# A change to a kernel

A Trainium2 kernel in raw Bass. Each change is traced through the code before it is run; then its result is given, and at the end why.

## The inputs

From the reference program:

~~~python
kernel_name = 'mk_conv_seq_d1_conv_nchw512_dae8b6'
_drawn_inputs = setup_inputs
def setup_inputs(seed: int = 0):
    np.random.seed(seed)
    _w = jnp.asarray
    def _rec_inputs():
        import jax
        import jax.numpy as jnp
        _gk = jax.random.key(seed)
        x = 7.22e-05 + 1 * jax.random.normal(jax.random.fold_in(_gk, 1), (16, 512, 32, 32), jnp.float32)
        return x
    x = _rec_inputs()
    def _L0_conv_setup():
        import jax, jax.numpy as jnp
        import numpy as np
        N_HEADS = 8
        key = jax.random.key(seed)
        k1, k2, k3 = jax.random.split(key, 3)
        B, C, H, W = (16, 512, 32, 32)
        x = jax.random.normal(k1, (B, C, H, W), dtype=jnp.float32)
        w_qkv = jax.random.normal(k2, (C, 3 * C), dtype=jnp.float32) * C ** (-0.5)
        b_qkv = jnp.zeros((3 * C,), dtype=jnp.float32)
        w_proj = jax.random.normal(k3, (C, C), dtype=jnp.float32) * C ** (-0.5)
        b_proj = jnp.zeros((C,), dtype=jnp.float32)
        return {'x': x, 'w_qkv': w_qkv, 'b_qkv': b_qkv, 'w_proj': w_proj, 'b_proj': b_proj}
    _L0_conv_all = _L0_conv_setup()
    _L0_conv_in = {k: v for k, v in _L0_conv_all.items() if k in ('w_qkv', 'b_qkv', 'w_proj', 'b_proj', )}
    del _L0_conv_all
    return {
        "x": x,
        "L0_conv_w_qkv": _L0_conv_in["w_qkv"],
        "L0_conv_b_qkv": _L0_conv_in["b_qkv"],
        "L0_conv_w_proj": _L0_conv_in["w_proj"],
        "L0_conv_b_proj": _L0_conv_in["b_proj"],
    }
def setup_inputs(seed=0):
    import zlib
    import numpy as np
    out = dict(_drawn_inputs(seed))
    spreads = {'L0_conv_b_qkv': (0.0, 0.1), 'L0_conv_b_proj': (0.0, 0.1)}
    factors = {}
    for name, (base, spread) in spreads.items():
        noise = np.random.default_rng([zlib.crc32(name.encode()), seed]).standard_normal(out[name].shape)
        drawn = base * np.exp(spread * noise) if base else spread * noise
        out[name] = jnp.asarray(drawn.astype(out[name].dtype))
    for name, factor in factors.items():
        out[name] = (out[name] * factor).astype(out[name].dtype)
    return out
~~~

## The kernel

This version passes the check below. Parts that the changes do not touch are left out, as marked.

~~~python
import concourse.bass as bass
from concourse import mybir
from contextlib import ExitStack
def attention_kernel(nc, x, w_qkv, b_qkv, w_proj, b_proj, out):
    f32, f32r = mybir.dt.float32, mybir.dt.float32r
    ACT = mybir.ActivationFunctionType
    ALU = mybir.AluOpType
    AXX = mybir.AxisListType.X
    P = 128
    BATCH, C, S = x.shape
    HEADS = 8
    D = C // HEADS
    SCALE = float(D) ** -0.5
    KT = C // P
    NH = 2
    HALF = S // NH
    IT = S // P
    UNITS = HEADS * IT
    HALVES = HEADS * NH
    RING = 3
    XRING = 4
    CHUNKS = KT * NH
    MOVES = 5
    TERMS = [(k, i, j) for k in range(KT) for i, j in ((0, 0), (0, 1), (1, 0))]
    NT = len(TERMS)
    GROUP = {0: ("v", 3), 6: ("out", -8), 8: ("out", -7), 14: ("out", -6), 16: ("out", -5),
             22: ("v", 4), 24: ("v", 5), 30: ("v", 6), 32: ("v", 7),
             38: ("out", -4), 40: ("out", -3), 46: ("out", -2), 48: ("out", -1),
             54: ("v", 8), 56: ("v", 9), 62: ("v", 10)}
    for head in range(HEADS):
# ... lines 31 to 37 stand in the diff
    X_SPLIT = {44 + c: c for c in range(CHUNKS)}
    X_LOAD = {c + (40 if c < XRING else 42): c for c in range(CHUNKS)}
    X_POOL = [c for c in range(CHUNKS) if c % KT < 2]
# ... lines 41 to 47 stand in the diff
    def tile_of(t, b, g):
        n, m = g // KT, g % KT
        return t[b, m * P:(m + 1) * P, n * HALF:(n + 1) * HALF]
    def cols(n):
        return slice(n * HALF, (n + 1) * HALF)
    class Body:
        def __init__(self, b, first=False, final=False, drain=False):
            self.b, self.first, self.drain = b, first, drain
            self.before, self.now, self.ahead = not first, not drain, not final and not drain
        def on(self, i, per):
            return self.before if i < 0 else self.now if i < per else self.ahead
        def at(self, per, i):
            return per * self.b + i if per * self.b + i > 0 else None
        def slot(self, unit, e):
            sums = (unit + 2) // 4
            return 2 * unit + e + (max(1, sums) if self.first and unit >= 0 else sums)
        def sum_slot(self, half):
            return 0 if self.drain else self.slot(4 * half + 5, 1) + 1
# ... lines 66 to 72 stand in the diff
    def bodies(body):
        for b in range(BATCH + 1):
            body(Body(b, first=b == 0, final=b == BATCH - 1, drain=b == BATCH))
    ctx = ExitStack()
    with ctx:
        def sb(name, shape, dt=f32):
            return ctx.enter_context(nc.sbuf_tensor(name, shape, dt))
        def sem(name):
            return ctx.enter_context(nc.semaphore(name))
        def dram(name, shape):
            return nc.dram_tensor(name, shape, f32, kind="Internal").ap()
        wq_d = dram("wq_d", [HEADS, P, 2, KT, P])
        wv_d = dram("wv_d", [2, P, 2, KT, 4 * D])
# ... lines 86 to 89 left out
        wv = sb("wv", [P, 2, KT, 4 * D], f32r)
        wp = [sb(f"wp_{s}", [P, KT, C], f32r) for s in "hl"]
        xs = [sb(f"x_{s}", [P, KT, S], f32r) for s in "hl"]
        v_hl = sb("v_hl", [P, IT, 6, P], f32r)
# ... lines 94 to 105 left out
        ring = [sb(f"ring{i}", [P, HALF]) for i in range(XRING)]
        stage = [sb(f"stage{i}", [P, HALF]) for i in range(2)]
        tmp = sb("tmp", [P, NH, HALF])
        rinv = sb("rinv", [P, NH, HALF])
# ... lines 110 to 112 left out
        s64 = [sb(f"s64_{i}", [D, 8]) for i in range(NH)]
        r64 = [sb(f"r64_{i}", [D, 8]) for i in range(NH)]
        nm = sb("nm", [P, IT], f32r)
        bqk = sb("bqk", [P, HEADS])
        bv = sb("bv", [P, KT])
        bp = sb("bp", [P, KT])
        W = 3 * C
# ... lines 120 to 129 stand in the diff
        ps_o = ctx.enter_context(nc.psum_tensor("ps_o", [P, HALF], f32))
# ... lines 131 to 144 stand in the diff
        wv_loaded = sem("wv_loaded")
        x_loaded = [sem(f"x_loaded{i}") for i in range(XRING)]
        x_high = sem("x_high")
        x_low = [sem(f"x_low{i}") for i in range(2)]
        qk_done = sem("qk_done")
        h_done = sem("h_done")
        l_done = sem("l_done")
        moved = [sem(f"moved{i}") for i in range(2)]
        q2_filled = [sem(f"q2_filled{i}") for i in range(NH)]
        s1_done = sem("s1_done")
        max_done = sem("max_done")
        max_stored = [sem(f"max_stored{i}") for i in range(NH)]
        max_loaded = [sem(f"max_loaded{i}") for i in range(NH)]
# ... lines 158 to 164 left out
        s64_loaded = [sem(f"s64_loaded{i}") for i in range(NH)]
        recip_done = sem("recip_done")
        recip_stored = [sem(f"recip_stored{i}") for i in range(NH)]
# ... lines 168 to 172 left out
        v_done = sem("v_done")
        vh_done = sem("vh_done")
        vl_done = sem("vl_done")
        osh_done = sem("osh_done")
        osl_done = sem("osl_done")
        prod_done = sem("prod_done")
# ... lines 179 to 194 stand in the diff
        def half_rows(half):
            at = half // 2 % 2 * D
            return slice(at, at + D), slice(D - at, P - at)
        block = ctx.enter_context(nc.Block())
        @block.sync
        def _(sp):
            def move_head(head):
                i = head % 2
                for dst, src in ((k1[i][0:D, :], qk_h[D:P, :]), (q1[i][0:D, :], qk_h[0:D, :]),
                                 (k1[i][D:P, :], qk_h[D:P, :]), (q1[i][D:P, :], qk_l[0:D, :]),
                                 (k2[i][D:P, :], qk_l[D:P, :])):
                    sp.dma_start(dst.bitcast(f32), src.bitcast(f32)).then_inc(moved[i], 16)
            def fill_q2(head, n):
                sp.dma_start(q2[D:P, cols(n)].bitcast(f32), q1[head % 2][0:D, cols(n)].bitcast(f32)
# ... lines 209 to 212 left out
            def load_max(n):
                sp.dma_start(q2[0:1, cols(n)].bitcast(f32), max_d[n:n + 1, :]).then_inc(max_loaded[n], 16)
            def load_wq(head):
# ... lines 216 to 242 stand in the diff
            for a in range(2):
                sp.dma_start(bv[a * D:(a + 1) * D, :], bvv[a, 2 * D:3 * D, :],
# ... lines 245 to 269 stand in the diff
                    h, u = divmod(U, IT)
                    if u == 0 and B.now:
                        if (v := at(SLOTS, B.slot(U - 1, 1) + 1)) is not None:
                            sp.wait_ge(st_done, v)
                        else:
                            sp.wait_ge(l_done, QK0)
                        if B.on(h + 1, HEADS):
                            move_head(h + 1)
                        fill_q2(h, 1)
                    if u == 2 and B.now:
                        sp.wait_ge(max_done, at(UNITS, 8 * h + 8))
                        store_max(1)
                    if u == 3 and B.now:
                        sp.wait_ge(max_stored[1], at(16 * HEADS, 16 * (h + 1)))
                        load_max(1)
# ... lines 285 to 290 stand in the diff
                    if u == 6 and B.on(h + 1, HEADS):
                        sp.wait_ge(max_done, at(UNITS, 8 * (h + 1) + 4))
                        store_max(0)
                    if u == 7 and B.on(h + 1, HEADS):
                        sp.wait_ge(max_stored[0], at(16 * HEADS, 16 * (h + 2)))
                        load_max(0)
                    if U % 4 == 2 and B.on(half := (U - 6) // 4, HALVES):
                        n, (rows, _) = half % 2, half_rows(half)
# ... lines 299 to 301 left out
                    if U % 4 == 3 and B.on(half := (U - 7) // 4, HALVES):
                        n = half % 2
                        sp.wait_ge(row_stored[n], at(16 * HEADS, 16 * (half // 2 + 1)))
                        sp.dma_start(s64[n][:], sum_d[n].rearrange("(p c) -> p c", p=D)).then_inc(s64_loaded[n], 16)
                    if U % 4 == 1 and B.on(half := (U - 9) // 4, HALVES):
                        n = half % 2
                        sp.wait_ge(recip_done, at(HALVES, half + 1))
                        sp.dma_start(rinv_d[n].rearrange("(p c) -> p c", p=D), r64[n][:]).then_inc(recip_stored[n], 16)
                    if U % 4 == 2 and B.on(half := (U - 10) // 4, HALVES):
                        n = half % 2
                        rows, _ = half_rows(half)
# ... lines 313 to 321 stand in the diff
                    if U in X_LOAD and B.ahead:
                        c = X_LOAD[U]
                        if c >= XRING:
                            i = (c - XRING) % KT // 2
                            sp.wait_ge(x_low[i], at(KT, KT + (c - XRING) // KT * 2 + (c - XRING) % 2 + 1))
                        elif c == 0:
                            sp.wait_ge(x_low[1], at(KT, KT))
                        sp.dma_start(ring[c % XRING][:], x_chunk(b + 1, c)).then_inc(x_loaded[c % XRING], 16)
# ... lines 330 to 340 left out
        def _(pe):
            def product(bank, left, right, terms):
                for e in terms:
                    k, i, j = TERMS[e]
                    mm = nc.tensor.matmul(bank[:], left(i, k), right(j, k), start=e == 0, stop=e == NT - 1)
                return mm
            def project_qk(bank, head, n, terms):
                return product(bank, lambda i, k: wq[head % 2][:, i, k, :],
                               lambda j, k: xs[j][:, k, cols(n)], terms)
            def project_out(bank, g, terms):
# ... lines 351 to 395 stand in the diff
                held = None if B.first else ("out", -9) if B.drain else ("v", 2)
                for U in range(UNITS):
                    h, u = divmod(U, IT)
                    n, i = u // 4, h % 2
                    if B.now:
                        if u % 4 == 0:
                            pe.wait_ge(q2_filled[n], at(16 * HEADS, 16 * (h + 1)))
                            pe.wait_ge(max_loaded[n], at(16 * HEADS, 16 * (h + 1)))
                        if u == IT - 1 and B.on(h + 2, HEADS):
                            pe.wait_ge(l_done, at(2 * HEADS, 2 * (h + 2) + 2))
                        for e in range(2):
# ... lines 407 to 411 left out
                            nc.tensor.matmul(st[slot % RING][:], k2[i][:, keys], q2[:, cols(n)],
                                             start=False, stop=True).then_inc(st_done, 1)
                    if B.on(event := U + MAX0, UNITS):
                        head, it = divmod(event, IT)
                        if it == 0:
                            pe.wait_ge(moved[head % 2], at(16 * MOVES * HEADS // 2, 16 * MOVES * (head // 2 + 1)))
                        pe.wait_ge(max_done, at(UNITS, event))
                        first_scores(head, it).then_inc(s1_done, 1)
                    kind, i, e = B.group(U)
# ... lines 421 to 426 stand in the diff
                            pe.wait_ge(out_ready, at(8, held[1] + 1))
                    part = range(e * NT // 2, (e + 1) * NT // 2)
# ... lines 429 to 435 stand in the diff
                        mm = project_qk(ps_g, head, n, part)
                        if e == 1:
# ... lines 438 to 445 stand in the diff
                        if e == 0 and i % 4 == 0:
                            pe.wait_ge(osl_done, at(8, i + 4))
                        mm = project_out(ps_g, i + 8, part)
                        if e == 1:
# ... lines 450 to 455 stand in the diff
                        pe.wait_ge(accl_done, at(HALVES, half + 1))
                        nc.tensor.matmul(st[slot % RING][:], ones[:], acc_h[:], start=True, stop=False)
                        nc.tensor.matmul(st[slot % RING][:], ones[:], acc_l[:], start=False, stop=True
                                         ).then_inc(st_done, 1)
                    if B.on(unit := U - 1, UNITS):
                        head, pair = unit // IT % HEADS, unit % 4
                        if head % 4 == 0 and unit % IT < 4:
                            pe.wait_ge(vl_done, at(8, head + pair + 1))
                        if pair == 0 and (v := at(HALVES, unit // 4)) is not None:
                            pe.wait_ge(half_done, v)
                        for e in range(2):
                            slot = unit % 2 * 2 + e
                            values = v_hl[:, 2 * pair + e, V_SLOT[head], :]
                            pe.wait_ge(pl_done, at(2 * UNITS, 2 * unit + e + 1))
                            nc.tensor.matmul(ps_o[:], values, p_h[:, slot, :],
                                             start=pair == 0 and e == 0, stop=False)
                            mm = nc.tensor.matmul(ps_o[:], values, p_l[:, slot, :],
                                                  start=False, stop=pair == 3 and e == 1)
                        mm.then_inc(pv_done, 1)
            bodies(body)
        @block.scalar
        def _(act):
            def qk_high(head, n, bank):
                nc.scalar.activation(qk_h[:, cols(n)], bank[:], ACT.Identity,
                                     bias=bqk[:, head % HEADS:head % HEADS + 1], scale=1.0).then_inc(h_done, 1)
            def v_high(i, bank):
                nc.scalar.activation(v_place(i)[:, :, :, 0:D], bank[:].rearrange("p (j a d) -> p j a d", j=2, a=4),
                                     ACT.Copy).then_inc(vh_done, 1)
            def split_x(c, src):
# ... lines 485 to 510 stand in the diff
                    h, u = divmod(U, IT)
                    if U % 4 == 1 and B.on(half := (U - 5) // 4, HALVES):
                        rows, other = half_rows(half)
                        act.wait_ge(pv_done, at(UNITS, 4 * half + 4))
# ... lines 515 to 526 stand in the diff
                            act.wait_ge(st_done, at(SLOTS, slot + 1))
                            if (v := at(2 * UNITS, 2 * (U - 2) + e + 1)) is not None:
                                act.wait_ge(acc_done, v)
                                act.wait_ge(pl_done, v)
                            nc.scalar.activation(p[:, to, :], st[slot % RING][:], ACT.Exp)
                            if e == 0 and (v := at(UNITS, U - 1)) is not None:
                                act.wait_ge(pv_done, v)
                            nc.scalar.activation(p_h[:, to, :], st[slot % RING][:], ACT.Exp).then_inc(st_free, 1)
                    kind, i, e = B.group(U)
                    if kind == "qk" and e == 1:
                        head, n = divmod(i, 2)
                        act.wait_ge(qk_done, at(16, i + 1))
                        if n == 0:
                            act.wait_ge(moved[(head - 1) % 2],
                                        at(16 * MOVES * HEADS // 2, 16 * MOVES * ((head - 1) // 2 + 1)))
                        qk_high(head, n, ps_g)
                    if kind == "v" and e == 1:
                        act.wait_ge(v_done, at(8, i + 1))
# ... lines 545 to 550 stand in the diff
                    if U % 4 == 1 and B.on(half := (U - 5) // 4, HALVES):
                        slot, (rows, _) = B.sum_slot(half), half_rows(half)
# ... lines 553 to 558 stand in the diff
                        if (n, k) == (1, 0):
                            act.wait_ge(prod_done, at(8, KT - 8))
                        nc.scalar.copy(os_h[:, k, :], o[:, k, cols(n)]).then_inc(osh_done, 1)
            bodies(body)
        @block.vector
        def _(dve):
            def qk_low(head, n, bank):
                nc.vector.scalar_tensor_tensor(out=qk_l[:, cols(n)], in0=bank[:],
                                               scalar=bqk[:, head % HEADS:head % HEADS + 1],
                                               in1=qk_h[:, cols(n)].bitcast(f32),
                                               op0=ALU.add, op1=ALU.subtract).then_inc(l_done, 1)
            def v_low(i, bank):
                v = v_place(i)
                nc.vector.tensor_tensor(v[:, :, :, D:P], bank[:].rearrange("p (j a d) -> p j a d", j=2, a=4),
                                        v[:, :, :, 0:D].bitcast(f32), ALU.subtract).then_inc(vl_done, 1)
            def add_probs(B, unit, e):
                probs = p[:, unit % 2 * 2 + e, :]
                dve.wait_ge(st_free, B.at(SLOTS, B.slot(unit, e) + 1))
                if unit % 4 == 0 and e == 0:
                    if (v := B.at(HALVES, unit // 4)) is not None:
                        dve.wait_ge(accl_done, v)
                    nc.vector.tensor_copy(acc[:], probs).then_inc(acc_done, 1)
                else:
                    dve.wait_ge(acc_done, B.at(2 * UNITS, 2 * unit + e))
                    nc.vector.tensor_tensor(acc[:], acc[:], probs, ALU.add).then_inc(acc_done, 1)
            def maximum(it):
                nc.vector.tensor_reduce(nm[:, it:it + 1], s1[:], AXX, ALU.max, negate=True).then_inc(max_done, 1)
            nc.vector.memset(ones[:].bitcast(f32), 1.0)
# ... lines 587 to 618 stand in the diff
                    h, u = divmod(U, IT)
                    if U % 4 == 1 and B.on(half := (U - 5) // 4, HALVES):
                        rows, _ = half_rows(half)
                        dve.wait_ge(acch_done, at(HALVES, half + 1))
                        nc.vector.tensor_tensor(acc_l[:], acc[:], acc_h[:].bitcast(f32), ALU.subtract
                                                ).then_inc(accl_done, 1)
                        dve.wait_ge(half_moved, at(HALVES, half + 1))
                        nc.vector.tensor_tensor(tmp[rows, half % 2, :], ps_o[rows, :], tmp[rows, half % 2, :],
                                                ALU.add).then_inc(half_done, 1)
                    if B.on(unit := U - 1, UNITS):
                        add_probs(B, unit, 0)
                    if B.on(event := U + MAX0, UNITS):
# ... lines 631 to 637 stand in the diff
                    if U % 4 == 0 and B.on(half := (U - 8) // 4, HALVES):
# ... lines 639 to 644 stand in the diff
                        qk_low(i // 2, i % 2, ps_g)
                    if kind == "v" and e == 1:
                        dve.wait_ge(vh_done, at(8, i + 1))
                        v_low(i, ps_g)
                    if kind == "out" and e == 1:
                        g = i + 8
                        dve.wait_ge(prod_done, at(8, i + 1))
                        dve.wait_ge(res_loaded[g % 2], at(16 * KT, 16 * (g // 2 + 1) - 16 * KT))
# ... lines 653 to 664 stand in the diff
            def split_x(c, src):
                k, n = c % KT, c // KT
                nc.gpsimd.tensor_tensor(xs[1][:, k, cols(n)], src, xs[0][:, k, cols(n)].bitcast(f32),
                                        ALU.subtract).then_inc(x_low[k // 2], 1)
# ... lines 669 to 674 stand in the diff
                    if B.now:
                        for e in range(2):
                            to = U % 2 * 2 + e
                            pool.wait_ge(st_free, at(SLOTS, B.slot(U, e) + 1))
                            if e == 0 and (v := at(UNITS, U - 1)) is not None:
                                pool.wait_ge(pv_done, v)
                            nc.gpsimd.tensor_tensor(p_l[:, to, :], p[:, to, :], p_h[:, to, :].bitcast(f32),
                                                    ALU.subtract).then_inc(pl_done, 1)
                    if U % 16 in (3, 7) and B.on(pair := (U - 19) // 16, KT):
                        n = U % 16 // 4
                        pool.wait_ge(half_done, at(HALVES, 4 * pair + 2 + n + 1))
                        for odd in range(2):
                            pool.wait_ge(rinv_loaded[2 * odd + n], at(16 * KT, 16 * (pair + 1)))
# ... lines 688 to 719 left out
~~~

## The check

Each version is built for the chip and then run in the instruction-level simulator with its race detector on. The run must end, and the outputs must be finite and agree with the reference within bounds. A version can fail by a data race, a semaphore race, a deadlock, NaN or inf, wrong values, a read of memory that it has not written, or a refusal by the build. The simulator fills memory that was never written with NaN and refuses most reads of bytes that still belong to an earlier tile. The race detector takes semaphore waits and drains, with what follows from them, as order. Queue order serves between TensorE's matmuls and transposes, except in the row-tile case below; on another engine it does not order a compute instruction's write after an earlier compute instruction's read, whatever the distance. It also counts as data races, when nothing orders them, two engines on one PSUM bank and 32-partition quadrant, reads included; two matmuls from different row tiles of one tiling mode into one bank and quadrant; and two Pool instructions in which different Q7 cores both read or both write the same 16 partitions, the cores being counted from each operand's start partition. A wait on an engine's compute instruction covers its earlier compute instructions. Most reads of SBUF or PSUM bytes last written under another tensor's name are refused, padding included.

## Change 1, to the kernel above

~~~diff
--- before.py
+++ after.py
@@ -31,7 +31,7 @@
         for n in range(NH):
             GROUP[8 * head + 2 + 2 * n] = ("qk", 2 * (head + 2) + n)
     PER_BATCH = {"qk": 16, "v": 8, "out": 8}
-    QK0, V0, MAX0 = 4, 3, 6
+    QK0, V0, MAX0 = 4, 4, 6
     V_HEADS = [0, 1, 2, 3, 6, 7, 4, 5]
     V_SLOT = [2, 3, 4, 5, 2, 3, 0, 1]
     V_FROM = (2, 0)
@@ -41,7 +41,9 @@
     OS_SPLIT = {1: (0, 0), 2: (0, 1), 3: (0, 2), 4: (0, 3), 18: (1, 0), 19: (1, 1), 20: (1, 2), 21: (1, 3)}
     RES_LOAD = {3: (0, 1), 11: (2,), 12: (3,), 35: (4,), 36: (5,), 43: (6,), 44: (7,)}
     OUT_STORE = {8: 0, 10: 1, 16: 2, 18: 3, 40: 4, 42: 5, 48: 6, 50: 7}
-    W_PARTS = 5
+    QK_PARTS, V_PARTS = 2, 3
+    WP_SPLIT = {13 + k: k for k in range(KT)}
+    BIAS_SUM, BIAS_ADD = 14, 16
     def x_chunk(b, c):
         k, n = c % KT, c // KT
         return x[b, k * P:(k + 1) * P, n * HALF:(n + 1) * HALF]
@@ -66,7 +68,7 @@
         def group(self, unit):
             for e in range(2):
                 kind, i = GROUP.get(unit - e, (None, 0))
-                if kind and self.on(i, PER_BATCH[kind]):
+                if kind and self.on(i, PER_BATCH[kind]) and not (self.first and kind == "v" and i < V0):
                     return kind, i, e
             return None, 0, 0
     SLOTS = 2 * UNITS + HALVES
@@ -120,10 +122,19 @@
         o_flat = o[:].rearrange("p a b -> p (a b)")
         os_flat = os_hl[:].rearrange("p i a b -> p (i a b)")
         p_hl_flat = p_hl[:].rearrange("p i a b -> p (i a b)")
-        w_stage = [o_flat[:, k % 2 * W:(k % 2 + 1) * W].rearrange("p (h c) -> p h c", h=HEADS) for k in range(KT)]
-        w_split = [(os_flat, p_hl_flat)[k % 2] for k in range(KT)]
-        wp_stage = o_flat[:, 0:KT * C].rearrange("p (k n) -> p k n", k=KT)
-        x_stage = [p[:, c, :] for c in range(4)] + [t[:] for t in ring]
+        p_flat = p[:].rearrange("p a b -> p (a b)")
+        v_flat = v_hl[:].rearrange("p j s c -> p (j s c)")
+        wp_flat = [t[:].rearrange("p k c -> p (k c)") for t in wp]
+        QKW, VW = 2 * HEADS * P, 2 * C
+        w_stage = [t.rearrange("p (h c) -> p h c", h=HEADS)
+                   for t in (o_flat[:, 0:W], o_flat[:, W:2 * W], p_flat[:, 0:W], o_flat[:, 0:W])]
+        qk_split = [t.rearrange("p (s h c) -> p s h c", s=2, h=HEADS)
+                    for t in (v_flat[:, 0:QKW], p_hl_flat[:, 0:QKW], wp_flat[0], os_flat[:, 0:QKW])]
+        v_split = [t.rearrange("p (s h d) -> p s h d", s=2, h=HEADS)
+                   for t in (os_flat[:, QKW:QKW + VW], os_flat[:, QKW + VW:QKW + 2 * VW], wp_flat[1][:, 0:VW],
+                             wp_flat[1][:, VW:2 * VW])]
+        wp_stage = o_flat[:, W:W + KT * C].rearrange("p (k n) -> p k n", k=KT)
+        x_stage = [t[:] for t in ring] + [t[:, n, :] for t in (tmp, rinv) for n in range(NH)]
         X_FIRST = [k + n * KT for k in range(KT) for n in range(NH)]
         st = [ctx.enter_context(nc.psum_tensor(f"st{i}", [P, HALF], f32)) for i in range(RING)]
         s1 = ctx.enter_context(nc.psum_tensor("s1", [P, S], f32))
@@ -131,14 +142,20 @@
         acc = ctx.enter_context(nc.psum_tensor("acc", [P, HALF], f32))
         ps_g = ctx.enter_context(nc.psum_tensor("ps_g", [P, HALF], f32))
         qk_banks = [ps_o, acc, st[0], st[1]]
-        v_banks = [ps_g, st[2], ps_o]
+        v_banks = [ps_g, st[2], ps_o, acc]
         const_loaded = sem("const_loaded")
         x_staged = [sem(f"x_staged{c}") for c in range(CHUNKS)]
         w_loaded = [sem(f"w_loaded{k}") for k in range(KT)]
         wp_loaded = sem("wp_loaded")
-        w_high = sem("w_high")
-        w_low = sem("w_low")
-        w_stored = [sem(f"w_stored{i}") for i in range(2)]
+        wqk_high = sem("wqk_high")
+        wqk_low = sem("wqk_low")
+        wv_high = sem("wv_high")
+        wv_low = sem("wv_low")
+        wv_last = sem("wv_last")
+        wqk_stored = [sem(f"wqk_stored{k}") for k in range(KT)]
+        wv_stored = sem("wv_stored")
+        wp_high = sem("wp_high")
+        bias_summed = sem("bias_summed")
         ready = sem("ready")
         bias_done = sem("bias_done")
         wq_loaded = [sem(f"wq_loaded{i}") for i in range(2)]
@@ -179,16 +196,12 @@
         out_ready = sem("out_ready")
         res_loaded = [sem(f"res_loaded{i}") for i in range(2)]
         stored = [sem(f"stored{i}") for i in range(2)]
-        def w_parts(k):
-            qk = [w_split[k][:, s * HEADS * P:(s + 1) * HEADS * P].rearrange("p (h c) -> p h c", h=HEADS)
-                  for s in range(2)]
-            v = [w_split[k][:, 2 * HEADS * P + s * C:2 * HEADS * P + (s + 1) * C].rearrange("p (h d) -> p h d", h=HEADS)
-                 for s in range(2)]
-            return [([t[:, :, 0:D] for t in qk], w_stage[k][:, :, 0:D], SCALE),
-                    ([t[:, :, D:P] for t in qk], w_stage[k][:, :, D:P], 1.0)] + [
-                    ([t[:, to:to + count, :] for t in v],
-                     w_stage[k][:, V_HEADS[to]:V_HEADS[to] + count, P:P + D], 1.0)
-                    for to, count in ((0, 4), (4, 2), (6, 2))]
+        def qk_parts(k):
+            return [([qk_split[k][:, s, :, i * D:(i + 1) * D] for s in range(2)],
+                     w_stage[k][:, :, i * D:(i + 1) * D], (SCALE, 1.0)[i]) for i in range(2)]
+        def v_parts(k):
+            return [([v_split[k][:, s, to:to + count, :] for s in range(2)],
+                     w_stage[k][:, V_HEADS[to]:V_HEADS[to] + count, P:P + D]) for to, count in ((0, 4), (4, 2), (6, 2))]
         def v_place(i):
             half, pair = i // 4 % 2, i % 4
             return v_hl[:, 2 * pair:2 * pair + 2, V_FROM[half]:V_FROM[half] + 4, :]
@@ -216,27 +229,31 @@
                 sp.dma_start(wq[head % 2][:].bitcast(f32), wq_d[head % HEADS]).then_inc(wq_loaded[head % 2], 16)
             def load_wv(half):
                 sp.dma_start(wv[:].bitcast(f32), wv_d[half]).then_inc(wv_loaded, 16)
-            def store_w(k):
+            def load_w(k):
+                sp.dma_start(w_stage[k], w_qkv[k * P:(k + 1) * P, :].rearrange("p (h c) -> p h c", h=HEADS)
+                             ).then_inc(w_loaded[k], 16)
+            def store_wqk(k):
+                sp.wait_ge(wqk_low, QK_PARTS * (k + 1))
                 for s in range(2):
-                    qk = w_split[k][:, s * HEADS * P:(s + 1) * HEADS * P].rearrange("p (h c) -> p h c", h=HEADS)
-                    v = w_split[k][:, 2 * HEADS * P + s * C:2 * HEADS * P + (s + 1) * C]
-                    sp.dma_start(wq_d[:, :, s, k, :].rearrange("h p c -> p h c"), qk.bitcast(f32)
-                                 ).then_inc(w_stored[k % 2], 16)
-                    sp.dma_start(wv_d[:, :, s, k, :].rearrange("a p c -> p a c"),
-                                 v.rearrange("p (a c) -> p a c", a=2).bitcast(f32)).then_inc(w_stored[k % 2], 16)
+                    sp.dma_start(wq_d[:, :, s, k, :].rearrange("h p c -> p h c"), qk_split[k][:, s].bitcast(f32)
+                                 ).then_inc(wqk_stored[k], 16)
+            def store_wv(k):
+                for s in range(2):
+                    sp.dma_start(wv_d[:, :, s, k, :].rearrange("a p (h d) -> p a h d", h=4),
+                                 v_split[k][:, s].rearrange("p (a h) d -> p a h d", a=2).bitcast(f32)
+                                 ).then_inc(wv_stored, 16)
             for i in range(2):
                 sp.sem_inc(stored[i], 16)
             sp.sem_inc(st_done, 1)
             sp.sem_inc(st_free, 1)
             for k in range(KT):
-                if k >= 2:
-                    sp.wait_ge(w_low, W_PARTS * (k - 1))
-                sp.dma_start(w_stage[k], w_qkv[k * P:(k + 1) * P, :].rearrange("p (h c) -> p h c", h=HEADS)
-                             ).then_inc(w_loaded[k], 16)
+                if k < KT - 1:
+                    load_w(k)
                 for c in (k, k + KT):
                     sp.dma_start(x_stage[c], x_chunk(0, c)).then_inc(x_staged[c], 16)
-                if k >= 2:
-                    store_w(k - 2)
+            sp.wait_ge(wqk_low, QK_PARTS)
+            sp.wait_ge(wv_low, V_PARTS)
+            load_w(KT - 1)
             bq = b_qkv.rearrange("(h c) -> c h", c=3 * D)
             sp.dma_start(bqk[:], bq[0:P, :], allow_slow_non_contiguous=True).then_inc(const_loaded, 16)
             bvv = b_qkv.rearrange("(k a c) -> a c k", a=2, c=3 * D)
@@ -245,25 +262,21 @@
                              allow_slow_non_contiguous=True).then_inc(const_loaded, 16)
             sp.dma_start(bp[:], b_proj.rearrange("(m c) -> c m", c=P),
                          allow_slow_non_contiguous=True).then_inc(const_loaded, 16)
-            for k in (2, 3):
-                sp.wait_ge(w_low, W_PARTS * (k + 1))
-                store_w(k)
-            sp.dma_start(wp_stage, w_proj.rearrange("(k p) n -> p k n", p=P)).then_inc(wp_loaded, 16)
-            for i in range(2):
-                sp.wait_ge(w_stored[i], 16 * 4 * 2)
-            load_wq(0)
-            load_wq(1)
-            load_wv(0)
+            store_wqk(0)
             sp.wait_ge(l_done, 2)
             move_head(0)
-            sp.wait_ge(qk_done, 2)
-            load_wq(2)
+            store_wqk(1)
             sp.wait_ge(moved[0], 16 * MOVES)
             fill_q2(0, 0)
+            store_wqk(2)
+            store_wqk(3)
             sp.wait_ge(max_done, 4)
             store_max(0)
             sp.wait_ge(max_stored[0], 16)
             load_max(0)
+            for k in range(KT):
+                sp.wait_ge(wqk_stored[k], 16 * 2)
+            load_wq(2)
             def body(B):
                 b, at = B.b, B.at
                 for U in range(UNITS):
@@ -285,6 +298,11 @@
                     if u == 3 and B.on(h + 3, HEADS):
                         sp.wait_ge(qk_done, at(2 * HEADS, 2 * (h + 1) + 2))
                         load_wq(h + 3)
+                    if U == 3 and B.first:
+                        sp.wait_ge(wv_low, V_PARTS * 3)
+                        sp.wait_ge(wv_last, V_PARTS)
+                        for k in range(KT):
+                            store_wv(k)
                     if u == 4 and B.on(h + 1, HEADS):
                         sp.wait_ge(st_done, at(SLOTS, B.slot(U - 1, 1) + 1))
                         fill_q2(h + 1, 0)
@@ -313,9 +331,13 @@
                         sp.wait_ge(recip_stored[n], at(16 * HEADS, 16 * (half // 2 + 1)))
                         sp.dma_start(rinv[rows, n, :], rinv_d[n:n + 1, :].broadcast_to([D, HALF])
                                      ).then_inc(rinv_loaded[half % 4], 16)
-                    if U == 4 and B.now:
+                    if U == (8 if B.first else 4) and B.now:
+                        if B.first:
+                            sp.wait_ge(wv_stored, 16 * 2 * KT)
                         sp.wait_ge(v_done, at(8, 4))
                         load_wv(1)
+                    if U == 9 and B.first:
+                        sp.dma_start(wp_stage, w_proj.rearrange("(k p) n -> p k n", p=P)).then_inc(wp_loaded, 16)
                     if U == 36 and B.ahead:
                         sp.wait_ge(v_done, at(8, 8))
                         load_wv(0)
@@ -351,45 +373,48 @@
                 m = g % KT
                 return product(bank, lambda i, k: wp[i][:, k, m * P:(m + 1) * P],
                                lambda j, k: os_hl[:, j, k, :], terms)
-            def project_v(bank, pair, tile):
+            def project_v(bank, pair, tile, weights):
                 for e in range(NT):
                     k, i, j = TERMS[e]
                     at = (2 * pair + tile) * P
                     mm = nc.tensor.matmul(bank[:, tile * 4 * D:(tile + 1) * 4 * D], xs[j][:, k, at:at + P],
-                                          wv[:, i, k, :], start=e == 0, stop=e == NT - 1)
+                                          weights(i, k), start=e == 0, stop=e == NT - 1)
                 return mm
             def first_scores(head, it):
                 for n in range(NH):
                     mm = nc.tensor.matmul(s1[:, cols(n)], q1[head % 2][:, it // 4 * HALF + it % 4:(it // 4 + 1) * HALF:4],
                                           k1[head % 2][:, cols(n)], start=True, stop=True)
                 return mm
-            for i in range(2):
-                pe.wait_ge(x_low[i], KT)
-            for i in range(QK0):
-                if i % 2 == 0:
-                    pe.wait_ge(wq_loaded[i // 2], 16)
-                project_qk(qk_banks[i], i // 2, i % 2, range(NT)).then_inc(qk_done, 1)
-            pe.wait_ge(wp_loaded, 16)
-            pe.wait_ge(const_loaded, 16 * 4)
-            for m in range(KT):
-                for k in range(KT):
-                    mm = nc.tensor.matmul(s1[:, m:m + 1], wp_stage[:, k, m * P:(m + 1) * P], bv[:, k:k + 1],
-                                          start=k == 0, stop=k == KT - 1)
-            mm.then_inc(s1_done, 1)
-            pe.wait_ge(wv_loaded, 16)
-            for i in range(V0):
-                if i == 2:
-                    pe.wait_ge(l_done, 1)
-                project_v(v_banks[i], i, 0)
-                project_v(v_banks[i], i, 1).then_inc(v_done, 1)
+            def first_v(pair, tile):
+                return project_v(v_banks[pair], pair, tile, lambda i, k: v_split[k][:, i, 0:4, :])
+            for k in range(KT):
+                pe.wait_ge(x_low[k // 2], NH * (k % 2 + 1))
+                pe.wait_ge(wqk_low, QK_PARTS * (k + 1))
+                for i in range(QK0):
+                    for e in range(k * NT // KT, (k + 1) * NT // KT):
+                        _, part, j = TERMS[e]
+                        mm = nc.tensor.matmul(qk_banks[i][:], qk_split[k][:, part, i // 2, :], xs[j][:, k, cols(i % 2)],
+                                              start=e == 0, stop=e == NT - 1)
+                    if k == KT - 1:
+                        mm.then_inc(qk_done, 1)
+            pe.wait_ge(wv_low, V_PARTS * 3)
+            pe.wait_ge(wv_last, V_PARTS)
+            for tile in range(2):
+                mm = first_v(0, tile)
+            mm.then_inc(v_done, 1)
             pe.wait_ge(moved[0], 16 * MOVES)
-            pe.wait_ge(bias_done, 2)
             for it in range(MAX0):
                 if it:
                     pe.wait_ge(max_done, it)
                 first_scores(0, it).then_inc(s1_done, 1)
+                pair, tile = 1 + it // 2, it % 2
+                if pair > 1:
+                    pe.wait_ge(l_done, pair - 1)
+                mm = first_v(pair, tile)
+                if tile == 1:
+                    mm.then_inc(v_done, 1)
             pe.wait_ge(l_done, QK0)
-            pe.wait_ge(vl_done, V0)
+            pe.wait_ge(vl_done, 2)
             pe.wait_ge(ready, 1)
             def body(B):
                 b, at = B.b, B.at
@@ -421,6 +446,8 @@
                     if kind and e == 0 and held:
                         if held[0] == "qk":
                             pe.wait_ge(l_done, at(16, held[1] + 1))
+                        elif held[0] == "bias":
+                            pe.wait_ge(bias_done, 2)
                         elif held[0] == "v":
                             pe.wait_ge(vl_done, at(8, held[1] + 1))
                         else:
@@ -429,7 +456,7 @@
                     if kind == "qk":
                         head, n = divmod(i, 2)
                         if e == 0:
-                            pe.wait_ge(wq_loaded[head % 2], at(16 * HEADS // 2, 16 * (head // 2 + 1)))
+                            pe.wait_ge(wq_loaded[head % 2], at(16 * HEADS // 2, 16 * (head // 2)))
                             if head == HEADS:
                                 for j in range(2):
                                     pe.wait_ge(x_low[j], at(KT, KT + 2 * (n + 1)))
@@ -438,8 +465,8 @@
                             mm.then_inc(qk_done, 1)
                     elif kind == "v":
                         if e == 0 and i % 4 == 0:
-                            pe.wait_ge(wv_loaded, at(16 * 2, 16 * (i // 4 + 1)))
-                        mm = project_v(ps_g, i % 4, e)
+                            pe.wait_ge(wv_loaded, at(16 * 2, 16 * (i // 4)))
+                        mm = project_v(ps_g, i % 4, e, lambda i, k: wv[:, i, k, :])
                         if e == 1:
                             mm.then_inc(v_done, 1)
                     elif kind == "out":
@@ -450,6 +477,18 @@
                             mm.then_inc(prod_done, 1)
                     if kind:
                         held = (kind, i)
+                    if U == BIAS_SUM and B.first:
+                        pe.wait_ge(l_done, held[1] + 1)
+                        pe.wait_ge(wp_loaded, 16)
+                        pe.wait_ge(const_loaded, 16 * 4)
+                        for m in range(KT):
+                            for k in range(KT):
+                                mm = nc.tensor.matmul(ps_g[:, m:m + 1], wp_stage[:, k, m * P:(m + 1) * P], bv[:, k:k + 1],
+                                                      start=k == 0, stop=k == KT - 1)
+                        mm.then_inc(bias_summed, 1)
+                        held = ("bias", 0)
+                    if U == 1 and B.first:
+                        pe.wait_ge(vl_done, V0)
                     if U % 4 == 1 and B.on(half := (U - 5) // 4, HALVES):
                         slot = B.sum_slot(half)
                         pe.wait_ge(st_free, at(SLOTS, slot - 2))
@@ -485,26 +524,25 @@
                 nc.scalar.activation(xs[0][:, c % KT, cols(c // KT)], src, ACT.Copy).then_inc(x_high, 1)
             for k in range(KT):
                 act.wait_ge(w_loaded[k], 16)
-                if k >= 2:
-                    act.wait_ge(w_stored[k % 2], 16 * 4)
-                for dst, src, scale in w_parts(k):
-                    nc.scalar.activation(dst[0], src, ACT.Copy, scale=scale).then_inc(w_high, 1)
+                for dst, src, scale in qk_parts(k):
+                    nc.scalar.activation(dst[0], src, ACT.Copy, scale=scale).then_inc(wqk_high, 1)
                 for c in (k, k + KT):
                     act.wait_ge(x_staged[c], 16)
                     split_x(c, x_stage[c])
-            act.wait_ge(wp_loaded, 16)
-            for i in range(2):
-                nc.scalar.activation(wp[0][:, 2 * i:2 * i + 2, :], wp_stage[:, 2 * i:2 * i + 2, :],
-                                     ACT.Copy).then_inc(w_high, 1)
+                for dst, src in v_parts(k):
+                    nc.scalar.activation(dst[0], src, ACT.Copy).then_inc(wv_high, 1)
             act.wait_ge(bias_done, 1)
             for i in range(QK0):
                 if i == 2:
-                    for j in range(V0):
-                        act.wait_ge(v_done, j + 1)
-                        v_high(j, v_banks[j])
                     act.wait_ge(moved[0], 16 * MOVES)
                 act.wait_ge(qk_done, i + 1)
                 qk_high(i // 2, i % 2, qk_banks[i])
+            act.wait_ge(wqk_stored[0], 16 * 2)
+            for i in range(V0):
+                act.wait_ge(v_done, i + 1)
+                v_high(i, v_banks[i])
+            act.wait_ge(wv_low, V_PARTS * 3)
+            act.wait_ge(wqk_stored[1], 16 * 2)
             def body(B):
                 b, at = B.b, B.at
                 for U in range(UNITS):
@@ -515,12 +553,6 @@
                         if (v := at(8, 2 * (half // 4) + half % 2 - 1)) is not None:
                             act.wait_ge(norm_done, v)
                         nc.scalar.copy(tmp[rows, half % 2, :], ps_o[other, :]).then_inc(half_moved, 1)
-                    if U in X_SPLIT and B.ahead:
-                        c = X_SPLIT[U]
-                        i = c % XRING
-                        act.wait_ge(x_loaded[i], at(16 * CHUNKS // XRING, 16 * (c // XRING + 1)))
-                        act.wait_ge(qk_done, at(16, 15 + c // KT))
-                        split_x(c, ring[i][:])
                     if B.now:
                         for e in range(2):
                             slot, to = B.slot(U, e), U % 2 * 2 + e
@@ -545,6 +577,13 @@
                         if (v := at(UNITS, (-16, 16, 48)[i // 4])) is not None:
                             act.wait_ge(pv_done, v)
                         v_high(i, ps_g)
+                    if U in WP_SPLIT and B.first:
+                        k = WP_SPLIT[U]
+                        act.wait_ge(wp_loaded, 16)
+                        for j in (2, 3):
+                            act.wait_ge(wqk_stored[j], 16 * 2)
+                        act.wait_ge(wv_stored, 16 * 2 * KT)
+                        nc.scalar.activation(wp[0][:, k, :], wp_stage[:, k, :], ACT.Copy).then_inc(wp_high, 1)
                     if U % 4 == 0 and B.on(half := (U - 4) // 4, HALVES):
                         act.wait_ge(acc_done, at(2 * UNITS, 8 * half + 8))
                         nc.scalar.copy(acc_h[:], acc[:]).then_inc(acch_done, 1)
@@ -553,6 +592,12 @@
                         row = slice(rows.start, rows.start + 1)
                         act.wait_ge(st_done, at(SLOTS, slot + 1))
                         nc.scalar.copy(rinv[row, half % 2, :], st[slot % RING][row, :]).then_inc(st_free, 1)
+                    if U in X_SPLIT and B.ahead:
+                        c = X_SPLIT[U]
+                        i = c % XRING
+                        act.wait_ge(x_loaded[i], at(16 * CHUNKS // XRING, 16 * (c // XRING + 1)))
+                        act.wait_ge(qk_done, at(16, 15 + c // KT))
+                        split_x(c, ring[i][:])
                     if U in OS_SPLIT and B.before:
                         n, k = OS_SPLIT[U]
                         act.wait_ge(norm_done, at(8, 2 * k + n + 1 - 8))
@@ -587,32 +632,41 @@
             nc.vector.memset(q2[0:D, :].bitcast(f32), 0.0)
             for i in range(2):
                 nc.vector.memset(k2[i][0:D, :].bitcast(f32), 0.0)
-            for k in range(KT):
-                for part, (dst, src, scale) in enumerate(w_parts(k)):
-                    dve.wait_ge(w_high, W_PARTS * k + part + 1)
+            def w_low_qk(k):
+                for part, (dst, src, scale) in enumerate(qk_parts(k)):
+                    dve.wait_ge(wqk_high, QK_PARTS * k + part + 1)
                     nc.vector.scalar_tensor_tensor(out=dst[1], in0=src, scalar=scale, in1=dst[0].bitcast(f32),
-                                                   op0=ALU.mult, op1=ALU.subtract).then_inc(w_low, 1)
+                                                   op0=ALU.mult, op1=ALU.subtract).then_inc(wqk_low, 1)
+            def w_low_v(k):
+                for part, (dst, src) in enumerate(v_parts(k)):
+                    dve.wait_ge(wv_high, V_PARTS * k + part + 1)
+                    nc.vector.tensor_tensor(dst[1], src, dst[0].bitcast(f32), ALU.subtract).then_inc(wv_low, 1)
+            w_low_qk(0)
+            w_low_v(0)
+            w_low_qk(1)
+            w_low_qk(2)
+            w_low_v(1)
+            w_low_qk(3)
+            dve.wait_ge(const_loaded, 16 * 4)
+            nc.vector.tensor_scalar(bqk[0:D, :], bqk[0:D, :], SCALE, None, ALU.mult).then_inc(bias_done, 1)
+            dve.wait_ge(bias_done, 1)
+            for i in range(2):
+                dve.wait_ge(h_done, i + 1)
+                qk_low(0, i, qk_banks[i])
+            w_low_v(2)
             for i in range(2):
                 nc.vector.memset(k2[i][0:1, :].bitcast(f32), 1.0).then_inc(ready, 1)
-            dve.wait_ge(const_loaded, 16 * 4)
-            nc.vector.tensor_scalar(bqk[0:D, :], bqk[0:D, :], SCALE, None, ALU.mult).then_inc(bias_done, 1)
-            for i in range(2):
-                dve.wait_ge(w_high, W_PARTS * KT + i + 1)
-                nc.vector.tensor_tensor(wp[1][:, 2 * i:2 * i + 2, :], wp_stage[:, 2 * i:2 * i + 2, :],
-                                        wp[0][:, 2 * i:2 * i + 2, :].bitcast(f32), ALU.subtract).then_inc(w_low, 1)
-            dve.wait_ge(bias_done, 1)
-            dve.wait_ge(s1_done, 1)
-            nc.vector.tensor_tensor(bp[:], s1[:, 0:KT], bp[:], ALU.add).then_inc(bias_done, 1)
-            for i in range(QK0):
-                if i == 2:
-                    for j in range(V0):
-                        dve.wait_ge(vh_done, j + 1)
-                        v_low(j, v_banks[j])
-                dve.wait_ge(h_done, i + 1)
-                qk_low(i // 2, i % 2, qk_banks[i])
             for it in range(MAX0):
-                dve.wait_ge(s1_done, it + 2)
+                if it == 4:
+                    for i in range(2):
+                        dve.wait_ge(h_done, i + 3)
+                        qk_low(1, i, qk_banks[i + 2])
+                dve.wait_ge(s1_done, it + 1)
                 maximum(it)
+            for i in range(V0):
+                dve.wait_ge(vh_done, i + 1)
+                v_low(i, v_banks[i])
+            dve.wait_ge(vl_done, V0)
             def body(B):
                 b, at = B.b, B.at
                 for U in range(UNITS):
@@ -631,7 +685,7 @@
                         head, it = divmod(event, IT)
                         if it % 4 == 0 and (v := at(16 * HEADS, 16 * head)) is not None:
                             dve.wait_ge(max_stored[it // 4], v)
-                        dve.wait_ge(s1_done, at(UNITS, event + 2))
+                        dve.wait_ge(s1_done, at(UNITS, event + 1))
                         maximum(it)
                     if B.on(unit := U - 1, UNITS):
                         add_probs(B, unit, 1)
@@ -639,6 +693,20 @@
                         n = half % 2
                         dve.wait_ge(s64_loaded[n], at(16 * HEADS, 16 * (half // 2 + 1)))
                         nc.vector.reciprocal(r64[n][:], s64[n][:]).then_inc(recip_done, 1)
+                    if U in X_SPLIT and B.ahead and X_SPLIT[U] not in X_POOL:
+                        c = X_SPLIT[U]
+                        k, n = c % KT, c // KT
+                        dve.wait_ge(x_high, at(CHUNKS, CHUNKS + c + 1))
+                        nc.vector.tensor_tensor(xs[1][:, k, cols(n)], ring[c % XRING][:], xs[0][:, k, cols(n)].bitcast(f32),
+                                                ALU.subtract).then_inc(x_low[1], 1)
+                    if U in WP_SPLIT and B.first:
+                        k = WP_SPLIT[U]
+                        dve.wait_ge(wp_high, k + 1)
+                        nc.vector.tensor_tensor(wp[1][:, k, :], wp_stage[:, k, :], wp[0][:, k, :].bitcast(f32),
+                                                ALU.subtract)
+                    if U == BIAS_ADD and B.first:
+                        dve.wait_ge(bias_summed, 1)
+                        nc.vector.tensor_tensor(bp[:], ps_g[:, 0:KT], bp[:], ALU.add).then_inc(bias_done, 1)
                     kind, i, e = B.group(U)
                     if kind == "qk" and e == 1:
                         dve.wait_ge(h_done, at(16, i + 1))
@@ -653,12 +721,6 @@
                         nc.vector.scalar_tensor_tensor(out=stage[g % 2][:], in0=ps_g[:],
                                                        scalar=bp[:, g % KT:g % KT + 1], in1=stage[g % 2][:],
                                                        op0=ALU.add, op1=ALU.add).then_inc(out_ready, 1)
-                    if U in X_SPLIT and B.ahead and X_SPLIT[U] not in X_POOL:
-                        c = X_SPLIT[U]
-                        k, n = c % KT, c // KT
-                        dve.wait_ge(x_high, at(CHUNKS, CHUNKS + c + 1))
-                        nc.vector.tensor_tensor(xs[1][:, k, cols(n)], ring[c % XRING][:], xs[0][:, k, cols(n)].bitcast(f32),
-                                                ALU.subtract).then_inc(x_low[1], 1)
             bodies(body)
         @block.gpsimd
         def _(pool):
@@ -669,6 +731,9 @@
             for i, c in enumerate(X_FIRST):
                 pool.wait_ge(x_high, i + 1)
                 split_x(c, x_stage[c])
+            for part, (dst, src) in enumerate(v_parts(KT - 1)):
+                pool.wait_ge(wv_high, V_PARTS * (KT - 1) + part + 1)
+                nc.gpsimd.tensor_tensor(dst[1], src, dst[0].bitcast(f32), ALU.subtract).then_inc(wv_last, 1)
             def body(B):
                 b, at = B.b, B.at
                 for U in range(UNITS):
~~~

### Trace

1. The hunks in order.
- `V0` 3→4. `QK_PARTS, V_PARTS = 2, 3`, `WP_SPLIT`, `BIAS_SUM`, `BIAS_ADD` are new. `group` skips v items below `V0` in body 0.
- Staging moves: `w_stage` into `o`/`p`; `qk_split` into `v_hl`, `p_hl`, `wp[0]`, `os_hl`; `v_split` into `os_hl` and `wp[1]`; `x_stage` into `ring`, `tmp`, `rinv`.
- `v_banks` gains `acc`, and the semaphores are split.
- SP: new weight stores, no prologue `load_wq(0/1)` or `load_wv(0)`; `store_wv` at U=3, `wp_stage` load at U=9.
- PE: the first products read the split buffers directly, V products interleave with scores, the bias sum goes to `ps_g` at U=14, and load counts drop by one.
- ACT/DVE: prologue reordered, wp split at U=13..16, X_SPLIT moved, s1 count drops by one. Pool: the V low part of k=3.

2. Sizes. W=1536, QKW=2048, VW=1024. `wp_stage` is `o_flat[1536:3584]` of 4096. `os_flat` is cut at 2048, 3072 and 4096, which its use as `os_hl[:, j, k, :]` with KT=4 and 512 columns supports. `v_flat` has 6144. `p_flat` has 2048 against 1536. `wp_flat` has 2048. All fit, and nothing new is allocated in SBUF.

3. Does the reload of `w_stage[3]` over `w_stage[0]` race? SP waits `wqk_low` 2 and `wv_low` 3. DVE does `w_low_qk(0)` and `w_low_v(0)` first, each after ACT's high part, so all reads of k=0 are done. ACT waits `w_loaded[3]` only at k=3, and DVE's first two calls need only k=0. No cycle.

4. Prologue QK products. ACT splits x as 0,4,1,5,..., the order of `X_FIRST`. PE waits `x_low[0]` 2 then 4, and `x_low[1]` 2 then 4, with `wqk_low` 2,4,6,8. For k=1 the terms are e=3..5, whose TERMS have k=1. `start` falls at e=0 and `stop` at e=11, in four separate banks, so no group's clearing reaches another. `qk_done` reaches 4.

5. Can PE and DVE block each other in the prologue? PE waits `wv_low` 9, whose last part follows `dve.wait_ge(h_done, i + 1)` for i=0,1. ACT supplies these after `bias_done` 1 (DVE, earlier) and `qk_done` 1,2 (PE, earlier). Then `l_done` 2 lets SP move head 0. In PE's loop it=4 needs `max_done` 4, which DVE gives before its `if it == 4`. There DVE needs `h_done` 4, from ACT after `moved[0]` and `qk_done` 4. PE it=5 needs `max_done` 5, which follows. No cycle. `s1_done` it+1 matches, as the bias product no longer counts there.

6. Banks of the first V tiles. Pair 0 uses `ps_g` and pair 1 `st[2]`, both unused so far. Pair 2 uses `ps_o` after `l_done` 1, and pair 3 uses `acc` after `l_done` 2; these are DVE's reads of qk banks 0 and 1, themselves after ACT's. The two tiles of a pair share a bank, but the first finishes its group before the second's `start`; the Trainium skill's PSUM page says bits are cleared, not data. The moving operand `v_split[k][:, i, 0:4, :]` is [128,4,64], contiguous, 256 elements for 256 columns.

7. Body entry. Slot of unit 0 is 1, so `st[1]`, then `st[2]`, then `st[0]`. PE waited `l_done` 4 and `vl_done` 2, which cover qk banks 2 and 3 and v bank 1. `ps_o` is next written at U=1 and `ps_g` at U=2, both after `if U == 1 and B.first: pe.wait_ge(vl_done, V0)`. DVE writes `acc` first in unit 0, after its own `dve.wait_ge(vl_done, V0)`; ACT's read precedes `vh_done`. Closed.

8. SBUF aliases at body entry. `v_hl`: ACT waits `wqk_stored[0]` 32, and PE's reads are covered by `qk_done`. `p`: `wv_low` 9 covers both reads of `w_stage[2]`. `p_h`: `wqk_stored[1]` 32 and `qk_done`. If the split reached `p_l`, Pool's write waits `st_free` from ACT after those waits. `tmp`/`rinv` as x stage are read by Pool; ACT first overwrites `tmp` at U=5 after `pv_done` 4, which PE gives after `pl_done`, later on Pool than its splits. Ring chunks 0..3 are reloaded from U=40, after `x_low[1]` 4. Closed.

9. Removed loads against counts. Head 2 is the first load of `wq[0]` and head 3 of `wq[1]`: `16 * (head // 2)` = 16 both. Head 8 needs 64, from heads 2,4,6,8. In batch 1 head 2 needs 64+16=80, the fifth load (head 10). `wv_loaded`: v4 needs 16 (`load_wv(1)`), v8 needs 32 (U=36), v4 of batch 1 needs 48. Each next load waits for the consumers of the one before. The DRAM reads follow `wqk_stored[k]` 32 for every k and `wv_stored` 128, the full total of eight DMAs. The store splits 8 heads into a=2, h=4, matching `a p (h d)`.

10. Is v3 produced once in batch 0? The prologue makes v0..v3 (`v_done` 4), and body 0 skips U=0. v4 at U=22 then waits count 5 on ACT. U=62 is v10, so batch 1 starts with v3 at U=0 and `held = ("v", 2)` still fits.

11. Bias sum. In body 0 U=12,13 are qk7, and the out items at 14 and 16 are off. PE at U=14 waits `l_done` held+1 = 8, `wp_loaded` 16, `const_loaded` 64, then writes `ps_g[:, 0:4]`. DVE at U=16 waits `bias_summed` and reads. The next use of `ps_g` is qk8 at U=18, where `held` is "bias" and PE waits `bias_done` 2. The bank has no concurrent user.

12. `wp_stage` load at U=9 covers `w_stage[1]` bytes. SP had waited `wv_low` 9 at U=3, after every DVE read of it. Its readers end at U=16; Pool's o writes reach that area only with pair 1, U=35, after `half_done` 7 from DVE, later than U=16. PE's read is covered by `bias_summed`.

13. wp split. ACT at U=13 waits `wqk_stored[2]`, `wqk_stored[3]` and `wv_stored` 128, so both halves of wp are stored out. DVE then follows `wp_high`. DVE's write of `wp[1]` has no increment. Does PE's first read have an order? The first out product is in body 1; PE passes `bias_done` 2 at U=18, and that DVE instruction comes after all four low parts. A wait on an engine's compute instruction covers its earlier compute instructions. Closed.

14. X_SPLIT moved. DVE at U=46 waits `x_high` from ACT at U=46. ACT before it needs PE's scores of U=46 and DVE adds up to unit 44, all earlier on DVE. DVE's maximum for U+6 also precedes it, so PE can go on. At U=44 ACT first copies acc, which needs 88 adds; DVE's unit 43 second add comes before. At U=51 ACT does qk_high(16), then chunk 7; DVE waits for the chunk, then does qk_low(16). ACT needs that low part for nothing at U=51. PE's qk16 at U=50 needs chunks 0..3 (done by 47), and qk17 at 52 needs 4..7 (done by 51). ACT's `qk_done` 15 and 16 are met at U=43 and 45.

15. Pool's low part of k=3 waits `wv_high` 10..12 and signals `wv_last` 1..3; PE and SP wait 3. Its source in `o` is overwritten only by Pool's own norm, from U=19 on, after a chain through `wv_last`, PE and `half_done`.

16. Every count and alias traced closes. The riskiest access is DVE's unsignalled `wp[1]` write over stored `v_split` bytes, closed by `act.wait_ge(wv_stored, 16 * 2 * KT)` before `wp_high` and by PE's `pe.wait_ge(bias_done, 2)` after. What remains is lines left out, and the builder's treatment of the 3-D moving operand. The forecast is a pass.

Verdict before the run: it passes the check (chance of passing: 82 in 100).

### Result

The version passed the check.

## Why change 1 passed

A near version deadlocked:

~~~text
DeadlockException: Deadlock detected!
simulate(): machine quiescent with 39 timeline(s) still parked — deadlock:
  core 0 I-31413: parked on SemWait { wait: SyncWait { sync_type: semaphore, id: 178, ant_name: Some("out_ready"), wait_mode: sem_ge_imm, wait_value: Some(123), wait_reg: None }, receive_overhead_ns: 29 }
  core 0 I-46230: parked on SemWait { wait: SyncWait { sync_type: semaphore, id: 177, ant_name: Some("prod_done"), wait_mode: sem_ge_imm, wait_value: Some(124), wait_reg: None }, receive_overhead_ns: 8 }
~~~

From that version to this one:

~~~diff
--- before.py
+++ after.py
@@ -332,5 +332,5 @@
                         sp.dma_start(rinv[rows, n, :], rinv_d[n:n + 1, :].broadcast_to([D, HALF])
                                      ).then_inc(rinv_loaded[half % 4], 16)
-                    if U == (8 if B.first else 4):
+                    if U == (8 if B.first else 4) and B.now:
                         if B.first:
                             sp.wait_ge(wv_stored, 16 * 2 * KT)
~~~

It holds in the drain body, `Body(BATCH, drain=True)`, where `now` is false and `first` is false, so the condition without `and B.now` picks U=4. With BATCH=16, `sp.wait_ge(v_done, at(8, 4))` there would ask for 8·16+4 = 132. V projections add 8 for each of 16 batches, 128 in all, and the drain body adds none. `and B.now` skips this wait and the `load_wv(1)` behind it.

The near version lacked that guard, so by the code SP stops at U=4 of the drain. The message names two starved waits, not SP's own. `out_ready` 123 is PE's wait at U=16 for item -6: 128-6+1. Likely, the residual for g=2, listed at U=11 in `RES_LOAD`, is never loaded, so DVE never signals it. `prod_done` 124 matches ACT's `at(8, KT - 8)` at U=18. DVE's wait for item -5 has the same count, but on this account DVE is still held at item -6. The SP lines that issue those residual loads are left out.

The deciding rule comes from the code: a wait on a count above the semaphore's final total never ends, and it blocks everything later on that queue.

On a chip. No chip run of this version is shown, and a pass in the simulator leaves that open.

The trace in hindsight. The forecast was right. Step 12 has one slip: by the columns that ACT reads from `o`, pair 1 with n=0 (U=35) fills `o_flat[1024:1536]`, just below `wp_stage`. The first Pool write into that area is then n=1 at U=39, after `half_done` 8, which is later still, so its conclusion holds. Step 9 missed the most: it recounted `wv_loaded` and the V loads for batches 0 and 1, but never ran the final or drain body, so the 132 against 128 and the `B.now` guard went unexamined. Step 1 also left this condition out of its list. Step 16 names the `wp[1]` alias as riskiest; its closing waits do hold. The pass settles the open doubt about the 3-D moving operand for the build and simulator only. Step 2 rested on left-out declarations of `o`, `p` and `os_hl`, and step 8 on an unprinted `p_hl` layout.

To carry over. When a change rewrites the condition around a wait in a loop with a drain pass, evaluate it for that last pass and compare the awaited count with the semaphore's final total.
